# A change to a kernel

A Trainium2 kernel in raw Bass. Each change is traced through the code before it is run; then its result is given, and at the end why.

## The inputs

From the reference program:

~~~python
kernel_name = 'mk_conv_attn_hybrid_d4_conv_nchw256_r2_570b21'
~~~

The reference program's inputs, by name, type and shape:

~~~text
x: float32 [4, 128, 32, 32]
L0_conv_Wq: float32 [128, 128]
L0_conv_Wk: float32 [128, 128]
L0_conv_Wv: float32 [128, 128]
L0_conv_bq: float32 [128]
L0_conv_bk: float32 [128]
L0_conv_bv: float32 [128]
L1_conv_dw_w: float32 [3, 128, 1, 3, 3]
L1_conv_dw_b: float32 [3, 128]
L1_conv_pw_w: float32 [3, 384, 128]
L1_conv_pw_b: float32 [3, 384]
L1_conv_pos_w: float32 [3, 128, 1, 3, 3]
L1_conv_pos_b: float32 [3, 128]
L1_conv_fusion_w: float32 [128, 384]
L1_conv_fusion_b: float32 [128]
L2_attn_WQ: float32 [128, 128]
L2_attn_WK: float32 [128, 128]
L2_attn_WV: float32 [128, 128]
L2_ffn_gate_w: float32 [128, 16]
L2_ffn_gate_b: float32 [16]
L2_ffn_w1: float32 [16, 128, 256]
L2_ffn_w2: float32 [16, 128, 256]
L2_ffn_w3: float32 [16, 256, 128]
L3_attn_edge_index: int32 [2, 32768]
L3_attn_edge_attr: float32 [32768, 3]
L3_attn_Wq: float32 [128, 128]
L3_attn_bq: float32 [128]
L3_attn_Wk: float32 [128, 128]
L3_attn_bk: float32 [128]
L3_attn_Wv: float32 [128, 128]
L3_attn_bv: float32 [128]
L3_attn_Wo: float32 [128, 128]
L3_attn_bo: float32 [128]
L3_attn_We: float32 [3, 8]
L3_attn_be: float32 [8]
L3_ffn_router_w: float32 [8, 128]
L3_ffn_w1: float32 [8, 128, 128]
L3_ffn_b1: float32 [8, 128]
L3_ffn_w2: float32 [8, 128, 128]
L3_ffn_b2: float32 [8, 128]
~~~

## The kernel

This version passes the check below. Parts that the changes do not touch are left out, as marked.

~~~python
import struct
from contextlib import ExitStack
import concourse.bass as bass
from concourse import mybir
F32 = mybir.dt.float32
BF16 = mybir.dt.bfloat16
U16 = mybir.dt.uint16
U32 = mybir.dt.uint32
I32 = mybir.dt.int32
ALU = mybir.AluOpType
ACT = mybir.ActivationFunctionType
AX = mybir.AxisListType
P = 128
B, C, H, W = 4, 128, 32, 32
N = H * W
TILES = B * N // P
HEADS, HD = 8, 16
# ... lines 18 to 31 left out
        for sem in self.sems:
# ... lines 33 to 35 left out
class Chain:
    def __init__(self, eng, sem, base=0):
        self.eng, self.sem, self.base, self.n = eng, sem, base, 0
    def __call__(self, ins):
        self.n += 1
        ins.then_inc(self.sem, 1)
        self.eng.wait_ge(self.sem, self.base + self.n)
# ... lines 43 to 47 left out
def at(t, i):
    if len(t.shape) == 3:
        return t[:, bass.ds(i, 1), :].rearrange("p o n -> p (o n)")
    return t[:, bass.ds(i, 1), :, :].rearrange("p o a n -> p (o a) n")
class Machine:
    def __init__(self, nc, ctx, ins):
        self.nc, self.ctx, self.ins = nc, ctx, ins
        self.xc = self.sb("x_channels", [P, B, N], F32)
        self.tt = self.xc[:].rearrange("p b (t c) -> p (b t) c", c=C)
        self.xnT = self.sb("normalised_channels", [P, B, N], F32)
        self.ident = self.sb("ident", [P, P], F32)
        self.identb = self.sb("identb", [P, P], BF16)
        self.sums_out, self.sums_in, self.inverse_out, self.inverse_in, self.gathered = (
            nc.alloc_semaphore(x) for x in ("sums_out", "sums_in", "inverse_out", "inverse_in", "gathered"))
# ... lines 62 to 64 left out
    def sb(self, name, shape, dt, ctx=None):
        return (ctx or self.ctx).enter_context(self.nc.sbuf_tensor(name, shape, dt))
    def psum(self, name, shape, ctx):
        return ctx.enter_context(self.nc.psum_tensor(f"{name}_bank", shape, F32))
    def sem(self, name, ctx):
        return ctx.semaphore(name)
# ... lines 71 to 73 left out
        zeroed, made, loaded = (m.sem(f"i_{x}", ctx) for x in ("zeroed", "made", "loaded"))
        block = ctx.enter_context(nc.Block())
        @block.sync
        def _(sp):
            sp.dma_start(m.xc[:], m.ins["x"].rearrange("b c h w -> c b (h w)")).then_inc(loaded, 16)
            sp.wait_ge(loaded, 16)
        @block.gpsimd
        def _(pool):
            pool.memset(m.ident[:], 0.0).then_inc(zeroed, 1)
            pool.memset(m.identb[:], 0.0).then_inc(zeroed, 1)
            pool.wait_ge(zeroed, 2)
            for one in (m.ident, m.identb):
                pool.affine_select(out=one[:], in_=one[:], compare_op=ALU.not_equal, fill=1.0, base=0,
                                   pattern=[[-1, P]], channel_multiplier=1).then_inc(made, 1)
            pool.wait_ge(made, 2)
def group_norm(m, name, out_of, eps=1e-5):
    nc = m.nc
    with Stage(nc) as ctx:
        sb = lambda n, s, dt=F32: m.sb(f"{name}_{n}", s, dt, ctx)
        group, stats, mv, moments = sb("group", [P, P]), sb("stats", [P, B * 2, 6]), sb("mv", [P, B, 2]), sb("moments", [P, 2, B])
        gm, rstd, tmp, epsb = sb("gm", [P, 2, B]), sb("rstd", [P, B]), sb("tmp", [P, B]), sb("eps", [P, 1])
        ps = m.psum(f"{name}_ps", [P, 2 * B], ctx)
        loaded, ready, summed, rooted, dve_step = (m.sem(f"{name}_{x}", ctx) for x in ("loaded", "ready", "summed", "rooted", "dve"))
        block = ctx.enter_context(nc.Block())
        @block.sync
        def _(sp):
            sp.dma_start(group[:], m.ins["c_group"]).then_inc(loaded, 16)
        @block.tensor
        def _(pe):
            pe.wait_ge(loaded, 16)
            pe.wait_ge(ready, 1)
            pe.matmul(ps[:], group[:], flat(moments[:]), start=True, stop=True).then_inc(summed, 1)
        @block.scalar
        def _(act):
            act.wait_ge(ready, 2)
            act.activation(tmp[:], rstd[:], ACT.Sqrt, bias=epsb[:]).then_inc(rooted, 1)
# ... lines 110 to 133 left out
def token_norm(m, name, keep=None, collected=None, beside=None, eps=1e-5):
    nc = m.nc
    G = 4
    GROUPS = TILES // G
    with Stage(nc) as ctx:
        sb = lambda n, s, dt=F32: m.sb(f"{name}_{n}", s, dt, ctx)
        xn = keep if keep is not None else sb("xn", [P, TILES, C])[:]
        stats, mv = sb("stats", [P, TILES, 6]), sb("mv", [P, TILES, 2])
        root, rstd, epsb = sb("root", [P, TILES]), sb("rstd", [P, TILES]), sb("eps", [P, 1])
        got = [sb(f"got{i}", [P, TILES, C]) for i in range(2)] if collected is not None else None
        ps = [m.psum(f"{name}_ps{i}", [P, G * P], ctx) for i in range(2)]
        beside_sync, beside_vector, beside_scalar, beside_tensor = beside(ctx) if beside else [None] * 4
        added, spread, ready, rooted, normed, turned, taken, dve_step = (
            m.sem(f"{name}_{x}", ctx) for x in ("added", "spread", "ready", "rooted", "normed", "turned", "taken", "dve"))
        block = ctx.enter_context(nc.Block())
        @block.sync
        def _(sp):
            if collected is not None:
                for g in range(GROUPS):
                    for i in range(2):
                        rows = collected.y[i * TILES * P:(i + 1) * TILES * P, :].rearrange("(p t) c -> p t c", t=TILES)
                        sp.dma_start(got[i][:, g * G:(g + 1) * G, :], rows[:, g * G:(g + 1) * G, :]).then_inc(m.fetched[g], 16)
            if beside:
                beside_sync(sp)
# ... lines 158 to 201 left out
        def _(pe):
            for g in range(GROUPS):
                if beside:
                    beside_tensor(pe, g)
                if g >= 2:
                    pe.wait_ge(taken, g - 1)
                pe.wait_ge(normed, G * (g + 1))
                for t in range(G):
                    last = pe.transpose(ps[g % 2][:, t * P:(t + 1) * P], xn[:, g * G + t, :], m.ident[:])
                last.then_inc(turned, 1)
def one_head_attention(m, name, wq, wk, wv, bq, bk, bv, scale, causal, routed=None, search=None):
    nc = m.nc
    T = N // P
    with Stage(nc) as ctx:
        sb = lambda n, s, dt=F32: m.sb(f"{name}_{n}", s, dt, ctx)
# ... lines 217 to 234 left out
        block = ctx.enter_context(nc.Block())
# ... lines 236 to 255 left out
            pool.tensor_copy(xs[:], m.xnT[:, 0, :]).then_inc(S["staged"], 1)
# ... lines 257 to 260 left out
                pool.tensor_copy(xs[:], m.xnT[:, b, :]).then_inc(S["staged"], 1)
# ... lines 262 to 269 left out
            def project(b, i):
                pe.wait_ge(S["staged"], b + 1)
                if not isinstance(b, int) or b > 0:
                    pe.wait_ge(S["exped"], b * T - 1 + i)
                    if causal:
                        pe.wait_ge(S["masked"], b * T - 1 + i)
                for h in range(2):
                    last = pe.matmul(s_ps[i][:, h * 512:(h + 1) * 512], w[:, i, :], xs[:, h * 512:(h + 1) * 512], start=True, stop=True)
                last.then_inc(S["qk_made"], 1)
# ... lines 279 to 385 left out
                dve.tensor_tensor(tile, r_ps[:, 0:P], tile, ALU.add).then_inc(S["added"], 1)
# ... lines 387 to 444 left out
def turn_activations(m, name, out=None):
    nc = m.nc
    G = 4
    with Stage(nc) as ctx:
        ps = [m.psum(f"{name}_ps{i}", [P, G * P], ctx) for i in range(4)]
        turned, taken, stored = (m.sem(f"{name}_{x}", ctx) for x in ("turned", "taken", "stored"))
        block = ctx.enter_context(nc.Block())
# ... lines 452 to 454 left out
        def _(pe):
            for g in range(GROUPS):
                if g >= 4:
                    pe.wait_ge(taken, g - 3)
                for t in range(G):
                    last = pe.transpose(ps[g % 4][:, t * P:(t + 1) * P], m.tt[:, g * G + t, :], m.ident[:])
                last.then_inc(turned, 1)
        @block.vector
        def _(dve):
            for g in range(GROUPS):
                dve.wait_ge(turned, g + 1)
                dve.tensor_copy(flat_x[:, g * G * P:(g + 1) * G * P], ps[g % 4][:]).then_inc(taken, 1)
        if out is not None:
            @block.sync
            def _(sp):
                for b in range(B):
                    sp.wait_ge(taken, (b + 1) * GROUPS // B)
                    sp.dma_start(out[b].rearrange("c h w -> c (h w)"), m.xc[:, b, :]).then_inc(stored, 16)
                sp.wait_ge(stored, B * 16)
# ... lines 474 to 481 left out
class HeadsFirst:
    def __init__(self, m, ctx, name, scratch, bias_parts=None):
# ... lines 484 to 486 left out
        self.cleared, self.biased = (m.nc.alloc_semaphore(f"{name}_{x}") for x in ("cleared", "biased"))
        self.qk_loaded, self.v_loaded = ([m.nc.alloc_semaphore(f"{name}_{x}_loaded{s}") for s in range(2)] for x in ("qk", "v"))
    def clear(self, pool):
        last = STACK + (6 if self.bias_parts is not None else 3)
# ... lines 491 to 511 left out
class HeadsEarly:
    def __init__(self, m, ctx, name, n, scratch):
# ... lines 514 to 516 left out
        self.cleared = m.nc.alloc_semaphore(f"{name}_cleared")
# ... lines 518 to 536 left out
def many_heads_attention(m, name, n, scratch, out, scale, bias_parts=None, ahead=None, early=None, first=None, later=()):
    nc = m.nc
    TN, CH = min(P, n), min(512, n)
    T, NH, NC = n // TN, n // CH, n // CH
# ... lines 541 to 548 left out
    G = R if whole else 1
# ... lines 550 to 556 left out
    SUMS = 4 * n // P
    with Stage(nc) as ctx:
        sb = lambda nm, s, dt=F32: m.sb(f"{name}_{nm}", s, dt, ctx)
# ... lines 560 to 569 left out
            spread, inverse, wide = sb("spread", [P, SUMS]), sb("inverse", [P, SUMS]), [sb(f"wide{i}", [P, n]) for i in range(2)]
# ... lines 571 to 577 left out
        scored, exped, mixed, kept, dve_step = (m.sem(f"{name}_{x}", ctx) for x in ("scored", "exped", "mixed", "kept", "dve"))
# ... lines 579 to 584 left out
        block = ctx.enter_context(nc.Block())
# ... lines 586 to 853 left out
        self.loaded = m.sem(f"scale{i}_loaded", ctx)
# ... lines 855 to 862 left out
def conv_head_inputs(m, name, sizes, scratch, padded, taps, ins, first):
# ... lines 864 to 866 left out
    FULL = N
    with Stage(nc) as ctx:
        sb = lambda nm, s, dt=F32: m.sb(f"{name}_{nm}", s, dt, ctx)
        weights = [ScaleWeights(m, ctx, i, ins) for i in range(3)]
        ROOM = max(FULL, B * (sizes[1] + 2) * sizes[1])
        src, pos = [sb(f"src{i}", [P, FULL]) for i in range(2)], [sb(f"pos{i}", [P, ROOM]) for i in range(2)]
# ... lines 873 to 882 left out
        block = ctx.enter_context(nc.Block())
        def size_of(r):
            i = ROUNDS[r][0]
            n = N if i < 2 else B * sizes[2] ** 2
            TN = min(P, sizes[i] ** 2)
# ... lines 888 to 905 left out
        def tokens(t, r, gaps=False):
# ... lines 907 to 934 left out
        def _(pool):
            for p in range(2):
                pool.memset(v[:, p, :].rearrange("p (t d) -> p t d", d=SLOT)[:, :, HD:SLOT], 1.0).then_inc(ones, 1)
            pool.wait_ge(ones, 2)
            first.clear(pool)
# ... lines 940 to 1015 left out
        def _(dve):
# ... lines 1017 to 1048 left out
            def pool_by_two(i):
                step = Chain(dve, pool_step, 2 * i)
                size, half, fine, coarse = sizes[i], sizes[i] // 2, padded[i], padded[i + 1]
# ... lines 1052 to 1086 left out
def head_inputs(m, name, scratch, first, wq, wk, wv, bq, bk, bv, k_scale):
    nc = m.nc
    n, T, CH = N, N // P, 512
    NC = n // CH
    with Stage(nc) as ctx:
        sb = lambda nm, s, dt=F32: m.sb(f"{name}_{nm}", s, dt, ctx)
        src = sb("src", [P, n])
# ... lines 1094 to 1098 left out
        ones, loaded, staged, qk_made, v_made, qk_kept, taken, cast, left, split, stored = (
            m.sem(f"{name}_{z}", ctx) for z in ("ones", "loaded", "staged", "qk_made", "v_made", "qk_kept", "taken", "cast", "left", "split", "stored"))
        block = ctx.enter_context(nc.Block())
# ... lines 1102 to 1127 left out
        def _(pool):
            for p in range(2):
                pool.memset(v[:, p, :].rearrange("p (t d) -> p t d", d=SLOT)[:, :, HD:SLOT], 1.0).then_inc(ones, 1)
            pool.wait_ge(ones, 2)
            first.clear(pool)
# ... lines 1133 to 1162 left out
        def _(dve):
            dve.sem_inc(taken, 1)
            dve.sem_inc(stored, 96)
            def split_batch(b, further):
# ... lines 1167 to 1172 left out
                bias = bvs[:].rearrange("p (o h d) -> p o h d", o=1, d=HD).broadcast_to((P, T, HEADS, HD))
# ... lines 1174 to 1183 left out
class Picks:
    def __init__(self, m, ctx, name, n_experts):
        self.one_hot = [m.sb(f"{name}_pick{i}", [P, TILES, n_experts], F32, ctx) for i in range(2)]
        self.weight = m.sb(f"{name}_weight", [P, TILES, 2], F32, ctx)
        self.slots = [m.sb(f"{name}_slots{i}", [P, TILES], U32, ctx) for i in range(2)]
def route(m, name, n_experts, gate, gate_bias, picks, combine=None, combineT=None):
    nc = m.nc
    E = n_experts
    with Stage(nc) as ctx:
        sb = lambda nm, s, dt=F32: m.sb(f"{name}_{nm}", s, dt, ctx)
        gw, gb, logits, iota = sb("gw", [P, E]), sb("gb", [P, E]), sb("logits", [P, TILES, E]), sb("iota", [P, E])
        top, index, indexf = sb("top", [P, TILES, 8]), sb("index", [P, TILES, 8], U32), sb("indexf", [P, TILES, 2])
        gap, odds, weight = sb("gap", [P, TILES]), sb("odds", [P, TILES]), picks.weight
        ps = m.psum(f"{name}_ps", [P, TILES, E], ctx)
        dT_ps = [m.psum(f"{name}_d{i}", [P, 512], ctx) for i in range(2)] if combineT is not None else None
        loaded, made, counted, compared, exped, combined, turned, taken, dve_step = (
            m.sem(f"{name}_{x}", ctx) for x in ("loaded", "made", "counted", "compared", "exped", "combined", "turned", "taken", "dve"))
        block = ctx.enter_context(nc.Block())
        n_loads = 2 if gate_bias is not None else 1
        @block.sync
        def _(sp):
            sp.dma_start(gw[:], gate).then_inc(loaded, 16)
            if gate_bias is not None:
                sp.dma_start(gb[:], gate_bias.rearrange("(o e) -> o e", o=1).broadcast_to((P, E))).then_inc(loaded, 16)
        @block.gpsimd
        def _(pool):
            pool.iota(iota[:], pattern=[[1, E]], base=0, channel_multiplier=0, allow_small_or_imprecise_dtypes=True).then_inc(counted, 1)
# ... lines 1211 to 1225 left out
        def _(act):
            act.wait_ge(compared, 1)
            act.activation(odds[:], gap[:], ACT.Exp).then_inc(exped, 1)
        @block.vector
        def _(dve):
# ... lines 1231 to 1249 left out
            numbers = iota[:].rearrange("p (o e) -> p o e", o=1).broadcast_to((P, TILES, E))
# ... lines 1251 to 1273 left out
def aim_spare(pool, zeros, zeroed, cleared, k):
# ... lines 1275 to 1279 left out
    pool.iota(zeros[:, :, C:C + 1], pattern=[[P, STEP_TILES]], base=SPARE + k * STEP_TILES * P, channel_multiplier=1,
              allow_small_or_imprecise_dtypes=True).then_inc(zeroed, 1)
# ... lines 1282 to 1287 left out
class EdgeSearch:
    CHUNK, KEYS = 2048, N // P
    def __init__(self, m, ctx, targets, attributes):
# ... lines 1291 to 1296 left out
        self.dram = m.nc.dram_tensor("edges_targets", [self.edges], U16, kind="Internal").ap()
    def place(self, ctx):
        m, E, K = self.m, self.edges, self.KEYS
        sb = lambda nm, s, dt=F32: m.sb(f"edges_{nm}", s, dt, ctx)
# ... lines 1301 to 1303 left out
        self.spot, self.miss, self.best, self.index = sb("spot", [P, self.chunks, K]), sb("miss", [P, self.chunks, K]), sb("best", [P, K]), sb("index", [P, K], U32)
        self.loaded, self.packed, self.sent, self.keyed, self.keys_set, self.searched, self.indexed, self.ones, self.dve_step = (
            m.sem(f"edges_{x}", ctx) for x in ("loaded", "packed", "sent", "keyed", "keys_set", "searched", "indexed", "ones", "dve"))
# ... lines 1307 to 1330 left out
        step = Chain(dve, self.dve_step)
# ... lines 1332 to 1350 left out
    def choose(self, dve):
        step = Chain(dve, self.dve_step, self.steps)
# ... lines 1353 to 1362 left out
def edge_bias(m, name, ctx, search, we, be, bias_parts):
    K = EdgeSearch.KEYS
    sb = lambda nm, s, dt=F32: m.sb(f"{name}_{nm}", s, dt, ctx)
    rows, rowsT, wb = search.rows, sb("rowsT", [4, N]), sb("wb", [4, HEADS])
    bias, rest, parts = sb("bias", [HEADS, N]), sb("rest", [HEADS, N]), sb("parts", [HEADS, 3, N], BF16)
    ps, b_ps = m.psum(f"{name}_ps", [P, N], ctx), m.psum(f"{name}_b", [P, N], ctx)
    weighted, masked, turned, kept, summed, biased, cast, left, split, stored = (
# ... lines 1370 to 1421 left out
def attend_and_route(m, name, wq, wk, wv, scale, routed, weights, gate, gate_bias):
    nc = m.nc
    T, E = N // P, 16
    with Stage(nc) as ctx:
        sb = lambda n, s, dt=F32: m.sb(f"{name}_{n}", s, dt, ctx)
# ... lines 1427 to 1431 left out
        stats, mv = sb("stats", [P, TILES, 6]), sb("mv", [P, TILES, 2])
        root, rstd, shift, epsb = sb("root", [P, T]), sb("rstd", [P, T]), sb("shift", [P, T]), sb("eps", [P, 1])
        xT = sb("xT", [P, N])
        gw, gb, logits = sb("gw", [P, E]), sb("gb", [P, E]), sb("logits", [P, T, E])
        top, index, indexf = sb("top", [P, T, 8]), sb("index", [P, T, 8], U32), sb("indexf", [P, T, 2])
        gap, odds, weight = sb("gap", [P, T]), sb("odds", [P, T]), sb("weight", [P, T, 2])
        numbers, segment, sixteen = sb("numbers", [P, E]), sb("segment", [P, E, T]), sb("sixteen", [P, E])
        one_hot, both = [sb(f"one_hot{i}", [P, E, T]) for i in range(2)], sb("both", [P, E, T])
        after, ones = sb("after", [P, P]), sb("ones", [P, P])
        filled, place, older = sb("filled", [P, E, T]), sb("place", [P, E, T]), sb("older", [P, E, T])
        count, room, last_shift, base = [sb(f"count{i}", [P, E]) for i in range(2)], [sb(f"room{i}", [P, E]) for i in range(2)], sb("last_shift", [P, E]), sb("base", [P, 1])
# ... lines 1443 to 1449 left out
        x_ps = m.psum(f"{name}_x", [P, 512], ctx)
        logits_ps, total_ps, within_ps = (x_ps[:, i * P:(i + 1) * P] for i in range(3))
        loaded, projected, proj_kept, scored, maxed, exped, masked, turned, turn_kept, mixed, added, dve_step = (
            m.sem(f"{name}_{x}", ctx) for x in ("loaded", "projected", "proj_kept", "scored", "maxed", "exped", "masked", "turned",
                                                "turn_kept", "mixed", "added", "dve"))
        spread, measured, rooted, shifted, normed, doubled, x_turned, x_taken, logits_made, compared, odds_made, weighed, armed, picked, counted, placed = (
            m.sem(f"{name}_{x}", ctx) for x in ("spread", "measured", "rooted", "shifted", "normed", "doubled", "x_turned", "x_taken", "logits_made",
                                                "compared", "odds_made", "weighed", "armed", "picked", "counted", "placed"))
# ... lines 1458 to 1503 left out
        def _(pe):
            def project(b, c):
# ... lines 1506 to 1527 left out
            def turn(g):
                b, t = divmod(g, T)
                pe.wait_ge(masked, g + 1)
                if g >= 1:
                    pe.wait_ge(turn_kept, g)
                if t == 4 or g == 0:
                    pe.wait_ge(proj_kept, 6 * min(b + 2, B) if g else 6)
                for j in range(t + 1):
                    last = pe.transpose(t_ps[:, j, :], prob[g % 2][:, j * P:(j + 1) * P], m.ident[:])
                last.then_inc(turned, 1)
# ... lines 1538 to 1594 left out
        def _(act):
# ... lines 1596 to 1614 left out
            def take_root(f):
                act.wait_ge(measured, (f + 1) * T)
                if f >= 1:
                    act.wait_ge(shifted, f)
                act.activation(root[:], mv[:, f * T:(f + 1) * T, 1], ACT.Sqrt, bias=epsb[:]).then_inc(rooted, 1)
            def normalise(f, first, end):
                act.wait_ge(shifted, f + 1)
                for t in range(first, end):
                    act.activation(rows[:, f * T + t, 0, 0:C], m.tt[:, f * T + t, :], ACT.Identity, bias=shift[:, t:t + 1], scale=rstd[:, t:t + 1]).then_inc(normed, 1)
# ... lines 1624 to 1631 left out
            def take_odds(f):
                act.wait_ge(compared, f + 1)
                act.activation(odds[:], gap[:], ACT.Exp).then_inc(odds_made, 1)
# ... lines 1635 to 1680 left out
        def _(dve):
# ... lines 1682 to 1703 left out
            def measure(g):
                dve.wait_ge(added, g + 1)
                dve.bn_stats(stats[:, g, :], m.tt[:, g, :]).then_inc(spread, 1)
                dve.wait_ge(spread, g + 1)
                dve.bn_aggr(mv[:, g, :], stats[:, g, :]).then_inc(measured, 1)
            def find_shift(f):
                dve.wait_ge(rooted, f + 1)
                dve.wait_ge(measured, (f + 1) * T)
                if f >= 1:
                    dve.wait_ge(normed, f * T)
                then(dve.reciprocal(rstd[:], root[:]))
                dve.scalar_tensor_tensor(out=shift[:], in0=mv[:, f * T:(f + 1) * T, 0], scalar=-1.0, in1=rstd[:], op0=ALU.mult, op1=ALU.mult).then_inc(shifted, 1)
            def choose(f):
# ... lines 1717 to 1807 left out
def routed_experts(m, name, n_experts, weights, routed):
# ... lines 1809 to 1812 left out
    with Stage(nc) as ctx:
# ... lines 1814 to 1816 left out
        xT, gate, hidT, w_now = pairs("xT", [P, P]), pairs("gate", [P, HC, P]), pairs("hidT", [P, HC, P]), pairs("w_now", [P, 2 * hidden])
        x_ps, h_ps, y_ps = ([m.psum(f"{name}_{x}{i}", [P, 512], ctx) for i in range(2)] for x in ("xp", "hp", "yp"))
        x_in, y_out = [m.sem(f"{name}_x_in{q}", ctx) for q in range(CHUNKS)], m.y_out
        x_turned, x_kept, opened, gated, made, mixed, y_kept, aimed, w_kept = (
# ... lines 1821 to 1824 left out
        def _(sp):
            for q in range(CHUNKS):
                sp.dma_start(xs[:, q * CHUNK:(q + 1) * CHUNK, :], x_tiles[:, q * CHUNK:(q + 1) * CHUNK, :]).then_inc(x_in[q], 16)
            for i in range(1, STEPS):
                for q in range(CHUNKS):
                    sp.wait_ge(y_kept, 2 + (i - 1) * ST + (q + 1) * CHUNK)
                    sp.dma_start(xs[:, q * CHUNK:(q + 1) * CHUNK, :], x_tiles[:, i * ST + q * CHUNK:i * ST + (q + 1) * CHUNK, :]).then_inc(x_in[q], 16)
        @block.gpsimd
        def _(pool):
            for i in range(STEPS):
                for j in range(ST):
                    pool.wait_ge(y_kept, 3 + i * ST + j)
                    pool.indirect_dma_start(out=routed.y, out_offset=bass.IndirectOffsetOnAxis(ap=aims[:, j:j + 1], axis=0),
                                            in_=ys[:, j, :], in_offset=None).then_inc(y_out[j // CHUNK], 16)
            for q in range(CHUNKS):
                pool.wait_ge(y_out[q], 16 * CHUNK * STEPS)
# ... lines 1841 to 1874 left out
        def _(act):
            act.sem_inc(x_kept, 2)
            for i in range(STEPS):
# ... lines 1878 to 1881 left out
                def open_gate(j):
                    act.wait_ge(opened, i * ST + j + 3)
                    act.wait_ge(made, i * ST + j + 1)
                    act.activation(gate[j % 2][:].rearrange("p k t -> p (k t)"), h_ps[j % 2][:, 0:hidden], ACT.Silu).then_inc(gated, 1)
                def keep_weights(j):
                    expert = act.value_load(routed.tile_expert[0:1, i * ST + j:i * ST + j + 1], min_val=0, max_val=E - 1)
                    act.wait_ge(opened, i * ST + j + 1)
                    act.activation(w_now[j % 2][:], w12[:, bass.ds(expert, 1), :].rearrange("p o h -> p (o h)"), ACT.Copy).then_inc(w_kept, 1)
# ... lines 1890 to 1896 left out
        def _(dve):
            dve.sem_inc(made, 2)
            dve.sem_inc(y_kept, 2)
            for i in range(STEPS):
                def make(j):
                    dve.wait_ge(gated, i * ST + j + 1)
                    dve.wait_ge(mixed, i * ST + j + 1)
                    dve.tensor_tensor(hidT[j % 2][:].rearrange("p k t -> p (k t)"), gate[j % 2][:].rearrange("p k t -> p (k t)"), h_ps[j % 2][:, hidden:2 * hidden], ALU.mult).then_inc(made, 1)
                def keep_y(j):
# ... lines 1906 to 1913 left out
                    dve.tensor_scalar(ys[:, j, :], y_ps[j % 2][:, 0:C], xs[:, j, C + 1:C + 2], None, ALU.mult).then_inc(y_kept, 1)
# ... lines 1915 to 1919 left out
def gelu_experts(m, name, n_experts, w1, b1, w2, b2, combine, combineT, xn):
    nc = m.nc
    E, TG = n_experts, 4
    GROUPS = TILES // TG
    with Stage(nc) as ctx:
# ... lines 1925 to 1930 left out
        loaded, staged, opened, made, mixed, biased, bias_added, added = (
            m.sem(f"{name}_{x}", ctx) for x in ("loaded", "staged", "opened", "made", "mixed", "biased", "bias_added", "added"))
        block = ctx.enter_context(nc.Block())
        @block.sync
        def _(sp):
            sp.dma_start(w1s[:], w1.rearrange("e c h -> c e h")).then_inc(loaded, 16)
            sp.dma_start(w2s[:], w2.rearrange("e h c -> h e c")).then_inc(loaded, 16)
            sp.dma_start(b1s[:], b1).then_inc(loaded, 16)
            sp.dma_start(b2s[:], b2).then_inc(loaded, 16)
        @block.tensor
        def _(pe):
            pe.wait_ge(loaded, 64)
            with pe.Fori(0, GROUPS) as g:
                x = m.xnT[:].rearrange("p b n -> p (b n)")[:, bass.ds(g * 512, 512)]
                pe.wait_ge(staged, g + 1)
# ... lines 1946 to 1948 left out
                last.then_inc(biased, 1)
                def closing(e):
                    pe.wait_ge(made, g * E + e + 1)
                    pe.wait_ge(added, 2 + g * E + e - 1)
# ... lines 1953 to 1955 left out
                for e in range(E):
                    if e >= 2:
                        pe.wait_ge(made, g * E + e - 1)
# ... lines 1959 to 1963 left out
        def _(act):
            act.wait_ge(loaded, 64)
            with act.Fori(0, GROUPS) as g:
                for e in range(E):
                    act.wait_ge(opened, g * E + e + 1)
                    if e >= 2:
                        act.wait_ge(mixed, g * E + e - 1)
                    act.activation(hid[e % 2][:], h_ps[e % 2][:], ACT.Gelu, bias=b1s[:, e:e + 1]).then_inc(made, 1)
        @block.vector
        def _(dve):
            dve.sem_inc(added, 2)
            dve.sem_inc(bias_added, 2)
            def stage_share(g):
                dve.tensor_copy(share[:], combineT[:, bass.ds(g, 1), :].rearrange("p o n -> p (o n)")).then_inc(staged, 1)
            def add_group(g, further):
                group = m.tt[:, bass.ds(g * TG, TG), :]
                dve.wait_ge(biased, g + 1)
                dve.tensor_tensor(group, group, b_ps[:].rearrange("p (t c) -> p t c", c=C), ALU.add).then_inc(bias_added, 1)
                dve.wait_ge(bias_added, 2 * g + 3)
                dve.tensor_tensor(group, group, xn[:, bass.ds(g * TG, TG), :], ALU.add).then_inc(bias_added, 1)
# ... lines 1984 to 1986 left out
                for e in range(E):
                    dve.wait_ge(mixed, g * E + e + 1)
                    dve.wait_ge(added, 2 + g * E + e)
                    for t in range(TG):
                        tile = m.tt[:, bass.ds(g * TG + t, 1), :].rearrange("p o c -> p (o c)")
                        weight = combine[:, bass.ds(g * TG + t, 1), e:e + 1].rearrange("p o e -> p (o e)")
                        last = dve.scalar_tensor_tensor(out=tile, in0=o_ps[e % 2][:, t * P:(t + 1) * P], scalar=weight, in1=tile, op0=ALU.mult, op1=ALU.add)
                    last.then_inc(added, 1)
            stage_share(0)
            with dve.Fori(0, GROUPS - 1) as g:
                add_group(g, True)
            add_group(GROUPS - 1, False)
class Ahead:
    def __init__(self, plain, padded):
        self.plain, self.padded = plain, padded
        self.loads = len(plain) + 8 * len(padded)
    def clear(self, pool, zeroed):
        for to, _ in self.padded:
            pool.memset(to[:], 0.0).then_inc(zeroed, 1)
    def load(self, sp, zeroed, loaded):
        for to, dram in self.plain:
            sp.dma_start(to, dram).then_inc(loaded, 16)
        sp.wait_ge(zeroed, len(self.padded))
        for to, rows in self.padded:
            for half in range(2):
                for j in range(4):
# ... lines 2013 to 2059 stand in the diff
    first_row, last_row = (rows * t - 1) // factor, (rows * t + rows) // factor
    return range(max(0, first_row) * side // P, min(last, last_row * side) // P + 1)
def fuse_and_norm(m, name, outs, wp, up2, up4, fbb, eps=1e-5):
    nc = m.nc
    T = N // P
    with Stage(nc) as ctx:
        sb = lambda nm, s, dt=F32: m.sb(f"{name}_{nm}", s, dt, ctx)
        f = [sb(f"f{i}", [P, 3, C]) for i in range(2)]
        xn, stats, mv = [sb(f"xn{i}", [P, T, C]) for i in range(2)], sb("stats", [P, TILES, 6]), sb("mv", [P, TILES, 2])
        root, rstd, epsb = sb("root", [P, TILES]), sb("rstd", [P, TILES]), sb("eps", [P, 1])
        f_ps = m.psum(f"{name}_f", [P, 4, C], ctx)
        ps = [m.psum(f"{name}_ps{i}", [P, T, C], ctx) for i in range(2)]
        x_ps = [m.psum(f"{name}_x{i}", [P, 512], ctx) for i in range(2)]
        projected, kept, fused, added, spread, measured, rooted, normed, turned, taken, dve_step = (
            m.sem(f"{name}_{x}", ctx) for x in ("projected", "kept_", "fused", "added", "spread", "measured", "rooted", "normed", "turned", "taken", "dve"))
        block = ctx.enter_context(nc.Block())
        @block.tensor
        def _(pe):
            def project(b):
                if b >= 1:
                    pe.wait_ge(kept, 2 * b)
                for k in range(2):
                    for half in range(2):
                        pe.matmul(f_ps[:, k, :], outs[1][:, half, b, k * P:(k + 1) * P], wp[1][:, half, :], start=(half == 0), stop=(half == 1))
                for half in range(2):
                    last = pe.matmul(f_ps[0:64, 2, :], outs[2][:, half, b, :], wp[2][:, half, :], start=(half == 0), stop=(half == 1))
                last.then_inc(projected, 1)
            def fuse(b):
                if b >= 2:
                    pe.wait_ge(added, b - 1)
                for t in range(T):
                    cols = slice(t * P, (t + 1) * P)
                    pe.matmul(ps[b % 2][:, t, :], m.xc[:, b, cols], m.ident[:], start=True, stop=False)
# ... lines 2093 to 2100 left out
            def turn(b):
                for h in range(2):
                    if b >= 1:
                        pe.wait_ge(taken, 2 * b + h - 1)
                    pe.wait_ge(normed, b * T + 4 * h + 4)
                    for t in range(4):
                        last = pe.transpose(x_ps[h][:, t * P:(t + 1) * P], xn[b % 2][:, 4 * h + t, :], m.ident[:])
                    last.then_inc(turned, 1)
# ... lines 2109 to 2117 left out
        def _(act):
            def take(b):
                for h in range(2):
                    act.wait_ge(turned, 2 * b + h + 1)
                    act.activation(m.xnT[:, b, h * 512:(h + 1) * 512], x_ps[h][:], ACT.Copy).then_inc(taken, 1)
            for b in range(B):
                act.wait_ge(measured, b + 1)
                act.activation(root[:, b * T:(b + 1) * T], mv[:, b * T:(b + 1) * T, 1], ACT.Sqrt, bias=epsb[:]).then_inc(rooted, 1)
# ... lines 2126 to 2129 left out
        def _(dve):
            step = Chain(dve, dve_step)
            step(dve.memset(epsb[:], eps))
            def keep(b):
# ... lines 2134 to 2138 left out
            def add(b):
                dve.wait_ge(fused, b + 1)
                dve.tensor_tensor(m.tt[:, b * T:(b + 1) * T, :], ps[b % 2][:], fbb[:].rearrange("p (o c) -> p o c", o=1).broadcast_to((P, T, C)), ALU.add).then_inc(added, 1)
            def measure(b):
                dve.wait_ge(added, b + 1)
                for t in range(b * T, (b + 1) * T):
                    dve.bn_stats(stats[:, t, :], m.tt[:, t, :]).then_inc(spread, 1)
                dve.wait_ge(spread, (b + 1) * T)
                for t in range(b * T, (b + 1) * T):
                    last = dve.bn_aggr(mv[:, t, :], stats[:, t, :])
                last.then_inc(measured, 1)
            def normalise(b):
                tiles = slice(b * T, (b + 1) * T)
                dve.wait_ge(measured, b + 1)
                dve.wait_ge(rooted, b + 1)
                if b >= 2:
                    dve.wait_ge(turned, 2 * b - 2)
                step(dve.reciprocal(rstd[:, tiles], root[:, tiles]))
                for t in range(T):
                    g = b * T + t
                    dve.tensor_scalar(xn[b % 2][:, t, :], m.tt[:, g, :], mv[:, g, 0:1], rstd[:, g:g + 1], ALU.subtract, ALU.mult).then_inc(normed, 1)
# ... lines 2160 to 2166 left out
def scaled_attention_block(m, ins):
    nc = m.nc
    sizes = (H, H // 2, H // 4)
    with ExitStack() as outer:
        scratch = [HeadScratch(nc, f"scale{i}", s * s) for i, s in enumerate(sizes)]
        first = HeadsFirst(m, outer, "scale0", scratch[0])
        with Stage(nc) as ctx:
# ... lines 2174 to 2177 left out
            with nc.Block() as block:
                @block.sync
                def _(sp):
                    for i in range(3):
                        for j, kind in enumerate(("dw", "pos")):
                            sp.dma_start(taps[i][:, j, 0:9], ins[f"L1_conv_{kind}_w"][i].rearrange("c o y x -> c (o y x)")).then_inc(tap_loaded, 16)
                            sp.dma_start(taps[i][:, j, 9:10], ins[f"L1_conv_{kind}_b"][i].rearrange("(c o) -> c o", o=1)).then_inc(tap_loaded, 16)
                    sp.wait_ge(tap_loaded, 12 * 16)
                @block.gpsimd
                def _(pool):
                    for one in padded:
                        pool.memset(one[:], 0.0).then_inc(bordered, 1)
                    pool.wait_ge(bordered, 3)
# ... lines 2191 to 2194 left out
        early = [None] + [HeadsEarly(m, outer, f"scale{i}", sizes[i] ** 2, scratch[i]) for i in (1, 2)]
        for i, s in enumerate(sizes):
            if i == 2:
                wp = [m.sb(f"fuse_w{i}", [P, 2, C], F32, outer) for i in range(3)]
                up2, up4, fb = m.sb("up2", [P, 2, N], F32, outer), m.sb("up4", [64, N], F32, outer), m.sb("fb", [P, C], F32, outer)
                fusion_w = ins["L1_conv_fusion_w"]
                ahead = Ahead([(up2[:], ins["c_up2"].rearrange("(k p) n -> p k n", p=P)), (up4[:], ins["c_up4"]),
                               (fb[:], ins["L1_conv_fusion_b"].rearrange("(o c) -> o c", o=1).broadcast_to((P, C)))],
                              [(wp[j], fusion_w[j * C:(j + 1) * C, :]) for j in range(3)])
            many_heads_attention(m, f"heads{i}", s * s, scratch[i], outs[i], HD ** -0.5, ahead=ahead if i == 2 else None,
                                 early=early[i], first=first if i == 0 else None, later=early[1:] if i == 0 else ())
        fuse_and_norm(m, "fuse", outs, wp, up2, up4, fb)
def hybrid_kernel(nc, ins, out):
    with ExitStack() as ctx:
        m = Machine(nc, ctx, ins)
        make_identities(m)
        search = EdgeSearch(m, ctx, ins["targets"], ins["attributes"])
        routed = Routed(m, ctx)
        group_norm(m, "gn0", lambda b: (m.xc[:, b, :], m.xnT[:, b, :]))
        one_head_attention(m, "attn0", *(ins[f"L0_conv_{x}"] for x in ("Wq", "Wk", "Wv", "bq", "bk", "bv")), 1.0, False, routed=routed, search=search)
        scaled_attention_block(m, ins)
        with ExitStack() as layer:
            weights = ExpertWeights(m, layer, 16, 2 * C, ins["L2_ffn_w1"], ins["L2_ffn_w2"], ins["L2_ffn_w3"])
            attend_and_route(m, "attn2", ins["L2_attn_WQ"], ins["L2_attn_WK"], ins["L2_attn_WV"], C ** -0.5, routed, weights, ins["L2_ffn_gate_w"], ins["L2_ffn_gate_b"])
            routed_experts(m, "experts2", 16, weights, routed)
        bias_parts = nc.dram_tensor("bias_parts", [3, HEADS, N], BF16, kind="Internal").ap()
        beside = lambda ctx: edge_bias(m, "edges", ctx, search, ins["L3_attn_We"], ins["L3_attn_be"], bias_parts)
        token_norm(m, "ln4", collected=routed, beside=beside)
        with ExitStack() as layer:
            heads_out = m.sb("heads_out", [P, 2, B, N], F32, layer)
            scratch = HeadScratch(nc, "edge", N)
            first = HeadsFirst(m, layer, "edge", scratch, bias_parts)
            head_inputs(m, "in3", scratch, first, *(ins[f"L3_attn_{x}"] for x in ("Wq", "Wk", "Wv", "bq", "bk", "bv")), k_scale=HD ** -0.5)
# ... lines 2228 to 2239 stand in the diff
    import numpy as np
    def line(fine):
        at_ = (np.arange(fine) + 0.5) / factor - 0.5
        weight = np.maximum(0.0, 1.0 - np.abs(at_[None, :] - np.arange(fine // factor)[:, None]))
        return weight / weight.sum(0, keepdims=True)
    return np.kron(line(H), line(W)).astype(np.float32)
def kernel(**inputs):
    import numpy as np
    from concourse import bacc
    from concourse.bass_utils import run_bass_kernel_spmd
    arrays = {name: np.asarray(a) for name, a in inputs.items()}
    for name in ("L0_conv_Wq", "L0_conv_Wk", "L0_conv_Wv", "L2_attn_WQ", "L2_attn_WK", "L2_attn_WV", "L1_conv_fusion_w", "L3_ffn_router_w", "L3_ffn_b1"):
        arrays[name] = arrays[name].T
    arrays["L1_conv_pw_w"] = arrays["L1_conv_pw_w"].transpose(0, 2, 1)
    arrays["targets"] = arrays.pop("L3_attn_edge_index")[1, ::-1]
    arrays["attributes"] = arrays.pop("L3_attn_edge_attr")[::-1]
    arrays["c_group"] = np.kron(np.eye(C // 4), np.full((4, 4), 0.25)).astype(np.float32)
    arrays["c_after"] = -np.tril(np.ones((P, P), np.float32))
    arrays["c_tril"] = np.tril(np.ones((P, P), np.float32))
    arrays["c_up2"], arrays["c_up4"] = spreading_matrix(2), spreading_matrix(4)
    nc = bacc.Bacc("TRN2", target_bir_lowering=False, num_devices=1)
    ins = {}
    for name in arrays:
        arrays[name] = np.ascontiguousarray(arrays[name])
        ins[name] = nc.dram_tensor(name, arrays[name].shape, mybir.dt.from_np(arrays[name].dtype), kind="ExternalInput").ap()
    out = nc.dram_tensor("out", (B, C, H, W), F32, kind="ExternalOutput").ap()
    hybrid_kernel(nc, ins, out)
    return run_bass_kernel_spmd(nc, [arrays], core_ids=[0]).results[0]["out"]
~~~

## The check

Each version is built for the chip and then run in the instruction-level simulator with its race detector on. The run must end, and the outputs must be finite and agree with the reference within bounds. A version can fail by a data race, a semaphore race, a deadlock, NaN or inf, wrong values, a read of memory that it has not written, or a refusal by the build. The simulator fills memory that was never written with NaN and refuses most reads of bytes that still belong to an earlier tile.

## Change 1, to the kernel above

~~~diff
--- before.py
+++ after.py
@@ -2013,47 +2013,164 @@
                     first = half * 64 + j * HD
                     sp.dma_start(to[j * SLOT:j * SLOT + HD, half, :], rows[first:first + HD, :]).then_inc(loaded, 16)
         sp.wait_ge(loaded, self.loads * 16)
-def output_projection(m, name, heads_out, wp, bob):
+def project_and_route(m, name, heads_out, wp, bob, n_experts, gate, combine, combineT, xn, eps=1e-5):
     nc = m.nc
-    T = N // P
+    T, E = N // P, n_experts
     with Stage(nc) as ctx:
         sb = lambda nm, s, dt=F32: m.sb(f"{name}_{nm}", s, dt, ctx)
-        src, total = [sb(f"src{i}", [P, 2, N]) for i in range(2)], [sb(f"total{i}", [P, T, C]) for i in range(2)]
+        stats, mv = sb("stats", [P, TILES, 6]), sb("mv", [P, TILES, 2])
+        root, rstd, shift, epsb = sb("root", [P, TILES]), sb("rstd", [P, TILES]), sb("shift", [P, TILES]), sb("eps", [P, 1])
+        gw, iota, logits = sb("gw", [P, E]), sb("iota", [P, E]), sb("logits", [P, T, E])
+        top, index, indexf = sb("top", [P, T, 8]), sb("index", [P, T, 8], U32), sb("indexf", [P, T, 2])
+        gap, odds, weight, one_hot = sb("gap", [P, T]), sb("odds", [P, T]), sb("weight", [P, T, 2]), [sb(f"one_hot{i}", [P, T, E]) for i in range(2)]
         ps = [m.psum(f"{name}_ps{i}", [P, T, C], ctx) for i in range(2)]
-        staged, made, taken, added = (m.sem(f"{name}_{x}", ctx) for x in ("staged", "made", "taken", "added"))
+        x_ps = m.psum(f"{name}_x", [P, 512], ctx)
+        logits_ps, d_ps = m.psum(f"{name}_l", [P, T, E], ctx), m.psum(f"{name}_d", [P, 2, 512], ctx)
+        loaded, counted, biased, made, added, spread, measured, rooted, shifted, normed, turned, taken = (
+            m.sem(f"{name}_{x}", ctx) for x in ("loaded", "counted", "biased", "made", "added", "spread", "measured", "rooted", "shifted", "normed", "turned", "taken"))
+        judged, compared, exped, combined, d_turned, d_taken, dve_step = (
+            m.sem(f"{name}_{x}", ctx) for x in ("judged", "compared", "exped", "combined", "d_turned", "d_taken", "dve"))
         block = ctx.enter_context(nc.Block())
+        numbers = iota[:].rearrange("p (o e) -> p o e", o=1).broadcast_to((P, T, E))
+        @block.sync
+        def _(sp):
+            sp.dma_start(gw[:], gate).then_inc(loaded, 16)
+        @block.gpsimd
+        def _(pool):
+            for b in range(B):
+                tiles = m.tt[:, b * T:(b + 1) * T, :]
+                pool.tensor_tensor(tiles, tiles, bob[:].rearrange("p (o c) -> p o c", o=1).broadcast_to((P, T, C)), ALU.add).then_inc(biased, 1)
+            pool.iota(iota[:], pattern=[[1, E]], base=0, channel_multiplier=0, allow_small_or_imprecise_dtypes=True).then_inc(counted, 1)
+        @block.tensor
+        def _(pe):
+            def project(b):
+                if b >= 2:
+                    pe.wait_ge(added, b - 1)
+                for t in range(T):
+                    for half in range(2):
+                        last = pe.matmul(ps[b % 2][:, t, :], heads_out[:, half, b, t * P:(t + 1) * P], wp[:, half, :], start=(half == 0), stop=(half == 1))
+                last.then_inc(made, 1)
+            def turn(b):
+                for h in range(2):
+                    if b or h:
+                        pe.wait_ge(taken, 2 * b + h)
+                    pe.wait_ge(normed, b * T + 4 * h + 4)
+                    for t in range(4):
+                        last = pe.transpose(x_ps[:, t * P:(t + 1) * P], xn[:, b * T + 4 * h + t, :], m.ident[:])
+                    last.then_inc(turned, 1)
+            def judge(b):
+                pe.wait_ge(loaded, 16)
+                pe.wait_ge(taken, 2 * b + 2)
+                if b >= 1:
+                    pe.wait_ge(compared, b)
+                for t in range(T):
+                    last = pe.matmul(logits_ps[:, t, :], m.xnT[:, b, t * P:(t + 1) * P], gw[:], start=True, stop=True)
+                last.then_inc(judged, 1)
+            def turn_weights(b):
+                pe.wait_ge(combined, b + 1)
+                for h in range(2):
+                    if b >= 1:
+                        pe.wait_ge(d_taken, 2 * b + h - 1)
+                    for t in range(4):
+                        last = pe.transpose(d_ps[0:E, h, t * P:(t + 1) * P], combine[:, b * T + 4 * h + t, :], m.ident[:])
+                    last.then_inc(d_turned, 1)
+            project(0)
+            project(1)
+            for b in range(B):
+                turn(b)
+                if b + 2 < B:
+                    project(b + 2)
+                judge(b)
+                if b >= 1:
+                    turn_weights(b - 1)
+            turn_weights(B - 1)
         @block.scalar
         def _(act):
-            act.sem_inc(made, 2)
-            with act.Fori(0, B // 2) as i:
-                for p in range(2):
-                    b = 2 * i + p
-                    act.wait_ge(made, b + 1)
-                    act.activation(src[p][:], heads_out[:, :, bass.ds(b, 1), :].rearrange("p h o n -> p (h o) n"), ACT.Copy).then_inc(staged, 1)
-        @block.tensor
-        def _(pe):
-            with pe.Fori(0, B // 2) as i:
-                for p in range(2):
-                    b = 2 * i + p
-                    pe.wait_ge(staged, b + 1)
-                    pe.wait_ge(taken, b + 1)
-                    for t in range(T):
-                        for half in range(2):
-                            last = pe.matmul(ps[p][:, t, :], src[p][:, half, t * P:(t + 1) * P], wp[:, half, :], start=(half == 0), stop=(half == 1))
-                    last.then_inc(made, 1)
+            def take_root(b):
+                act.wait_ge(measured, b + 1)
+                act.activation(root[:, b * T:(b + 1) * T], mv[:, b * T:(b + 1) * T, 1], ACT.Sqrt, bias=epsb[:]).then_inc(rooted, 1)
+            def normalise(b):
+                act.wait_ge(shifted, b + 1)
+                for g in range(b * T, (b + 1) * T):
+                    act.activation(xn[:, g, :], m.tt[:, g, :], ACT.Identity, bias=shift[:, g:g + 1], scale=rstd[:, g:g + 1]).then_inc(normed, 1)
+            def take(b):
+                for h in range(2):
+                    act.wait_ge(turned, 2 * b + h + 1)
+                    act.activation(m.xnT[:, b, h * 512:(h + 1) * 512], x_ps[:], ACT.Copy).then_inc(taken, 1)
+            def take_odds(b):
+                act.wait_ge(compared, b + 1)
+                act.activation(odds[:], gap[:], ACT.Exp).then_inc(exped, 1)
+            for b in range(B):
+                take_root(b)
+                if b >= 1:
+                    take_odds(b - 1)
+                normalise(b)
+                take(b)
+            take_odds(B - 1)
         @block.vector
         def _(dve):
-            dve.sem_inc(taken, 2)
-            dve.sem_inc(added, 2)
-            with dve.Fori(0, B // 2) as i:
-                for p in range(2):
-                    b = 2 * i + p
-                    dve.wait_ge(made, b + 3)
-                    dve.wait_ge(added, b + 1)
-                    dve.tensor_tensor(total[p][:], ps[p][:], bob[:].rearrange("p (o c) -> p o c", o=1).broadcast_to((P, T, C)), ALU.add).then_inc(taken, 1)
-                    dve.wait_ge(taken, b + 3)
-                    tokens = at(m.xc, b)
-                    dve.tensor_tensor(tokens, tokens, total[p][:].rearrange("p t c -> p (t c)"), ALU.add).then_inc(added, 1)
+            step = Chain(dve, dve_step)
+            step(dve.memset(epsb[:], eps))
+            def measure(b):
+                tiles = slice(b * T, (b + 1) * T)
+                dve.wait_ge(made, b + 1)
+                dve.wait_ge(biased, b + 1)
+                dve.tensor_tensor(m.tt[:, tiles, :], m.tt[:, tiles, :], ps[b % 2][:], ALU.add).then_inc(added, 1)
+                dve.wait_ge(added, b + 1)
+                for t in range(b * T, (b + 1) * T):
+                    dve.bn_stats(stats[:, t, :], m.tt[:, t, :]).then_inc(spread, 1)
+                dve.wait_ge(spread, (b + 1) * T)
+                for t in range(b * T, (b + 1) * T):
+                    last = dve.bn_aggr(mv[:, t, :], stats[:, t, :])
+                last.then_inc(measured, 1)
+            def find_shift(b):
+                tiles = slice(b * T, (b + 1) * T)
+                dve.wait_ge(rooted, b + 1)
+                dve.wait_ge(measured, b + 1)
+                step(dve.reciprocal(rstd[:, tiles], root[:, tiles]))
+                dve.scalar_tensor_tensor(out=shift[:, tiles], in0=mv[:, tiles, 0], scalar=-1.0, in1=rstd[:, tiles], op0=ALU.mult, op1=ALU.mult).then_inc(shifted, 1)
+            def choose(b):
+                dve.wait_ge(judged, b + 1)
+                step(dve.tensor_copy(logits[:], logits_ps[:]))
+                for t in range(T):
+                    last = dve.max(top[:, t, :], logits[:, t, :])
+                step(last)
+                if b >= 1:
+                    dve.wait_ge(exped, b)
+                dve.tensor_tensor(gap[:], top[:, :, 1], top[:, :, 0], ALU.subtract).then_inc(compared, 1)
+                for t in range(T):
+                    last = dve.max_index(index[:, t, :], top[:, t, :], logits[:, t, :])
+                step(last)
+                step(dve.tensor_copy(indexf[:], index[:, :, 0:2]))
+                dve.wait_ge(counted, 1)
+                for i in range(2):
+                    last = dve.tensor_tensor(one_hot[i][:], numbers, indexf[:, :, i:i + 1].broadcast_to((P, T, E)), ALU.is_equal)
+                step(last)
+            def weigh(b):
+                dve.wait_ge(exped, b + 1)
+                step(dve.tensor_scalar(weight[:, :, 1], odds[:], 1.0, None, ALU.add))
+                step(dve.reciprocal(weight[:, :, 0], weight[:, :, 1]))
+                step(dve.tensor_tensor(weight[:, :, 1], weight[:, :, 0], odds[:], ALU.mult))
+                for i in range(2):
+                    last = dve.tensor_tensor(one_hot[i][:], one_hot[i][:], weight[:, :, i:i + 1].broadcast_to((P, T, E)), ALU.mult)
+                step(last)
+                dve.tensor_tensor(combine[:, b * T:(b + 1) * T, :], one_hot[0][:], one_hot[1][:], ALU.add).then_inc(combined, 1)
+            def take_weights(b):
+                for h in range(2):
+                    dve.wait_ge(d_turned, 2 * b + h + 1)
+                    dve.tensor_copy(combineT[:, 2 * b + h, :], d_ps[0:E, h, :]).then_inc(d_taken, 1)
+            measure(0)
+            find_shift(0)
+            for b in range(B):
+                if b + 1 < B:
+                    measure(b + 1)
+                choose(b)
+                if b + 1 < B:
+                    find_shift(b + 1)
+                weigh(b)
+                if b >= 1:
+                    take_weights(b - 1)
+            take_weights(B - 1)
 def coarse_chunks(t, factor):
     side, rows = W // factor, P // W
     last = side * side - 1
@@ -2228,12 +2345,9 @@
             wo, bo = m.sb("wo", [P, 2, C], F32, layer), m.sb("bo", [P, C], F32, layer)
             ahead = Ahead([(bo[:], ins["L3_attn_bo"].rearrange("(o c) -> o c", o=1).broadcast_to((P, C)))], [(wo, ins["L3_attn_Wo"])])
             many_heads_attention(m, "heads3", N, scratch, heads_out, 1.0, bias_parts, ahead, first=first)
-            output_projection(m, "project", heads_out, wo, bo)
-        with ExitStack() as layer:
             combine, combineT = m.sb("combine3", [P, TILES, 8], F32, layer), m.sb("combineT3", [8, TILES // 4, 512], F32, layer)
             xn = m.sb("xn5", [P, TILES, C], F32, layer)
-            token_norm(m, "ln5", keep=xn[:])
-            route(m, "route3", 8, ins["L3_ffn_router_w"], None, Picks(m, layer, "pick3", 8), combine, combineT)
+            project_and_route(m, "route3", heads_out, wo, bo, 8, ins["L3_ffn_router_w"], combine, combineT, xn)
             gelu_experts(m, "experts3", 8, ins["L3_ffn_w1"], ins["L3_ffn_b1"], ins["L3_ffn_w2"], ins["L3_ffn_b2"], combine, combineT, xn)
         turn_activations(m, "to_channels", out)
 def spreading_matrix(factor):
~~~

### Trace

1. The diff, in order.
 - `output_projection` is replaced by `project_and_route`. The `src` and `total` buffers and the three Fori loops go.
 - New SBUF tensors are statistics, `gw`, `iota`, `logits`, `top`, `index`, `indexf`, `gap`, `odds`, `weight` and `one_hot`.
 - PSUM is `ps0/ps1` [P,8,128], `x_ps`, `logits_ps` [P,8,8] and `d_ps` [P,2,512].
 - There are nineteen semaphores. New bodies run on sync, gpsimd, tensor, scalar and vector.
 - In `hybrid_kernel`, `token_norm("ln5")`, `route("route3")` and a layer boundary go. `combine`, `combineT` and `xn` move into the layer of `heads_out`, and `gelu_experts` runs there.

2. PSUM space. Each `ps` is 4096 B, two banks; with `x_ps` one, `logits_ps` one and `d_ps` two, the sum is 4+1+1+2 = 8 banks, exactly the eight that the Trainium skill's PSUM page gives. Does `logits_ps` at 256 B push `d_ps` off a bank boundary? The old `route` put [P,32,8], 1024 B, before two [P,512] tensors that PE fills and DVE drains. Packed by bytes, those two tensors would share a bank. The name suffix `_bank` also points to one bank start per tensor, though the allocator itself is not printed. This stays a small residual risk.

3. SBUF space. `heads_out` (2·4·1024·4 = 32 KiB) now lives on beside `xn` 16 KiB, `combineT` 16 KiB and `combine` 1 KiB. The removed stage held 24 KiB of `src` and `total`. The new tensors come after the large attention stage has closed, and `gelu_experts` shows small tensors. The full total cannot be formed, but nothing printed comes near the limit.

4. Pool. `pool.tensor_tensor(tiles, tiles, bob...)` is SBUF only and legal for this engine, with `bob` loaded by `ahead` in the earlier stage as before. Four adds cover disjoint batches and raise `biased` to 4. DVE's `wait_ge(biased, b + 1)` precedes its own add into the same batch. Could DVE and Pool touch one batch together? No: batch b's Pool add is complete by that wait, and Pool's later adds hit other batches.

5. `project`. It reads `heads_out[:, half, b, ...]` directly, F32 on both operands, in place of the ACT copy `src`. The old copy read the same whole slices, so the same bytes are written beforehand. Each t has a start=True, then a start=False matmul on 128 columns. A later start in the same bank clears only bits of a finished group. `project(2)` waits `added` 1 and `project(3)` waits 2, which are the DVE reads of `ps[0]` and `ps[1]`. Token n = t·128+p lands in `ps[:, t, :]`, matching `m.tt`.

6. `measure`, `take_root`, `find_shift`. The add is waited through `added`, the eight `bn_stats` through `spread` = 8(b+1), and the last `bn_aggr` raises `measured`. `epsb` is waited by `step` before any `measured`, so ACT's Sqrt sees it. `rstd` is waited by `step`, then `shift` raises `shifted`; ACT's normalise waits `shifted` b+1. Columns are separate for each batch, so there is no reuse hazard.

7. `turn` and `take` on one `x_ps`. Trip (b,h) is item 2b+h and waits `taken` 2b+h: (0,1) waits 1, (1,0) waits 2, (3,1) waits 7. This is exactly every earlier drain. `normed` 8b+4h+4 gives four tiles: 4, 8, 12, and 32 at the last. `judge(b)` waits `taken` 2b+2, so both halves of `m.xnT` are there, and `loaded` 16 covers `gw`.

8. `logits_ps`. `judge(b)` for b ≥ 1 waits `compared` b. That increment follows `step(dve.tensor_copy(logits[:], logits_ps[:]))` on DVE, so the read is over. Eight start=True matmuls write disjoint columns with no open accumulation.

9. `choose` and `weigh` buffers. `gap` is rewritten after `exped` b, hence after ACT's read. Can ACT overwrite `odds` while `weigh(b-1)` still reads it? Its reads end in a waited `step` before DVE reaches `choose(b)`, and ACT waits `compared` b+1. `index`, `indexf`, `top` and `logits` have waited steps after each reader. The final combine add reads `one_hot` with no `step`. The next `one_hot` write comes after waited steps on later DVE instructions, and the VectorE queue is strict FIFO by the Trainium skill's PSUM page. The read is thus behind those completions.

10. `d_ps`. `turn_weights(b)`, half h, waits `d_taken` 2b+h−1: (1,0) waits 1, (1,1) waits 2, (3,1) waits 6. The previous drain of bank h is drain 2(b−1)+h+1, the same number. Output `d_ps[0:E, h, ...]` is [8,128] from a [128,8] input with the 128-row identity. `combineT[:, 2b+h]` holds tiles 8b+4h to 8b+4h+3, the grouping `gelu_experts` reads.

11. Deadlock trial.
 - First trip: PE projects 0 and 1; DVE measures 0; ACT roots 0; DVE shifts 0; ACT normalises 0. PE turns both halves against ACT's takes, projects 2 on `added` 1, then judges 0. DVE meanwhile does `measure(1)` on `made` 2, then `choose(0)` on `judged` 1.
 - ACT trip 1: root 1 on `measured` 2, odds 0 on `compared` 1, then normalise on `shifted` 2. DVE's `find_shift(1)` needs only `rooted` 2 from ACT, issued before odds 0; `weigh(0)` then needs `exped` 1.
 - Middle: PE turns 1, projects 3, judges 1, and turns weights 0 on `combined` 1. DVE's `take_weights(0)` comes after `choose(1)` and `weigh(1)`. PE reaches its turn without needing `combined` 2.
 - Last: `judge(3)` waits `compared` 3. `choose(3)` raises `compared` 4, and ACT runs odds 3 after `take(3)`. `weigh(3)` raises `combined` 4; PE's `turn_weights(2)` waited only `combined` 3 and `d_taken` 4. `take_weights(2)` then frees the final turn. No cycle remains.

12. Semaphores. Each has one incrementing engine, and every count is monotone. `Chain` counts only its own `step` calls, so unchained increments do not disturb it.

13. Values. gap = second − first, odds = exp(gap), w0 = 1/(1+odds), w1 = w0·odds: a two-way softmax with finite odds ≤ 1. `xn` = x·rstd − mean·rstd is the usual norm. Is `m.tt` needed unnormalised by `gelu_experts`? The new code leaves the projected sum there. The old `token_norm` body is left out, but its `keep` argument gives `xn` its own buffer. `m.xnT` is filled in batch order as `gelu_experts` indexes it.

14. Weighing. The riskiest new access is PE's reuse of the single-bank `x_ps` and of `d_ps` beside DVE and ACT reads; `pe.wait_ge(taken, 2 * b + h)` and `pe.wait_ge(d_taken, 2 * b + h - 1)` close it. What is left is allocator padding and unseen space. The forecast is a pass.

Verdict before the run: it passes the check (chance of passing: 86 in 100).

### Result

The version passed the check.

## Why change 1 passed

A near version deadlocked:

~~~text
DeadlockException: Deadlock detected!
simulate(): machine quiescent with 33 timeline(s) still parked — deadlock:
  core 0 I-19834: parked on SemWait { wait: SyncWait { sync_type: semaphore, id: 156, ant_name: Some("route3_d_taken"), wait_mode: sem_ge_imm, wait_value: Some(1), wait_reg: None }, receive_overhead_ns: 29 }
  core 0 I-19963: parked on SemWait { wait: SyncWait { sync_type: semaphore, id: 149, ant_name: Some("route3_turned"), wait_mode: sem_ge_imm, wait_value: Some(5), wait_reg: None }, receive_overhead_ns: 8 }
[cut]
~~~

From that version to this one (the hunks that bear on the fault; 2 others are left out):

~~~diff
--- before.py
+++ after.py
@@ -2025,6 +2025,6 @@
         gap, odds, weight, one_hot = sb("gap", [P, T]), sb("odds", [P, T]), sb("weight", [P, T, 2]), [sb(f"one_hot{i}", [P, T, E]) for i in range(2)]
         ps = [m.psum(f"{name}_ps{i}", [P, T, C], ctx) for i in range(2)]
-        x_ps = m.psum(f"{name}_x", [P, 2, 512], ctx)
-        logits_ps, d_ps = m.psum(f"{name}_l", [P, T, E], ctx), m.psum(f"{name}_d", [P, 512], ctx)
+        x_ps = m.psum(f"{name}_x", [P, 512], ctx)
+        logits_ps, d_ps = m.psum(f"{name}_l", [P, T, E], ctx), m.psum(f"{name}_d", [P, 2, 512], ctx)
         loaded, counted, biased, made, added, spread, measured, rooted, shifted, normed, turned, taken = (
             m.sem(f"{name}_{x}", ctx) for x in ("loaded", "counted", "biased", "made", "added", "spread", "measured", "rooted", "shifted", "normed", "turned", "taken"))
@@ -2070,8 +2070,8 @@
                 pe.wait_ge(combined, b + 1)
                 for h in range(2):
-                    if b or h:
-                        pe.wait_ge(d_taken, 2 * b + h)
+                    if b >= 1:
+                        pe.wait_ge(d_taken, 2 * b + h - 1)
                     for t in range(4):
-                        last = pe.transpose(d_ps[0:E, t * P:(t + 1) * P], combine[:, b * T + 4 * h + t, :], m.ident[:])
+                        last = pe.transpose(d_ps[0:E, h, t * P:(t + 1) * P], combine[:, b * T + 4 * h + t, :], m.ident[:])
                     last.then_inc(d_turned, 1)
             project(0)
@@ -2103,8 +2103,8 @@
             for b in range(B):
                 take_root(b)
+                if b >= 1:
+                    take_odds(b - 1)
                 normalise(b)
                 take(b)
-                if b >= 1:
-                    take_odds(b - 1)
             take_odds(B - 1)
         @block.vector
@@ -2159,5 +2159,5 @@
                 for h in range(2):
                     dve.wait_ge(d_turned, 2 * b + h + 1)
-                    dve.tensor_copy(combineT[:, 2 * b + h, :], d_ps[0:E, :]).then_inc(d_taken, 1)
+                    dve.tensor_copy(combineT[:, 2 * b + h, :], d_ps[0:E, h, :]).then_inc(d_taken, 1)
             measure(0)
             find_shift(0)
~~~

The easiest break is a wait cycle among PE, ACT and DVE. `turn_weights(0)` stands before `turn(2)` on PE, and `take_weights(0)` stands after `weigh(1)` on DVE, which needs `exped` 2.

In the near version `take_odds(b - 1)` followed `take(b)`, and the one-bank `d_ps` made PE wait `pe.wait_ge(d_taken, 2 * b + h)`. The message fits. `route3_d_taken` with value 1 is the wait of `turn_weights(0)` at h=1. `route3_turned` with value 5 is `take(2)` at h=0. The parked engines, likely PE and ACT, are inferred from those waits.

The cycle runs: `take(2)` needs `turn(2)`; that stands behind `turn_weights(0)`; that needs `d_taken` 1; that needs `weigh(1)`; that needs `take_odds(1)`, queued behind `take(2)`.

Here `take_odds(b - 1)` precedes `normalise(b)`, so `take_odds(1)` stands before `take(2)` and waits only for `compared` 2. With two banks, `pe.wait_ge(d_taken, 2 * b + h - 1)` asks nothing at b=0. By hand either edit alone cuts this cycle (not run). The rule comes from the code: each engine's program keeps its order, so a wait cannot depend on work queued behind it. The pass itself was simulated; a chip run was not.

The trace in hindsight. The forecast was right, and step 11 decided it: "odds 0 on `compared` 1, then normalise" and "PE reaches its turn without needing `combined` 2" are the two orders that the near version broke. Step 14 weighs bank reuse as the riskiest access and leaves the wait order out, though step 11 had covered it.

Step 3 is false in "`gelu_experts` shows small tensors": its allocation lines are left out, so no size is shown.

Step 2 rests on the unseen allocator, step 3 on unseen space, and step 13 on the left-out body of `token_norm`. The build and run settle the fit in PSUM and SBUF, and the agreement of the values.

To carry over. When a pipelined kernel merges stages over several engines, list each engine's program order and check that no wait needs an increment queued behind it, above all where a shared bank adds a wait for its drain.
